# A change to a kernel

A Trainium2 kernel in raw Bass. Each change is traced through the code before it is run; then its result is given, and at the end why.

## The inputs

From the reference program:

~~~python
kernel_name = 'mk_adj_resnorm_d1_adj_1024_871dae'
_drawn_inputs = setup_inputs
def setup_inputs(seed: int = 0):
    np.random.seed(seed)
    _w = jnp.asarray
    def _rec_inputs():
        import jax
        import jax.numpy as jnp
        _gk = jax.random.key(seed)
        x = -0.0002928 + 1 * jax.random.normal(jax.random.fold_in(_gk, 1), (4096, 1024), jnp.float32)
        _a = jax.random.bernoulli(jax.random.fold_in(_gk, 2), 0.00195312, (4096, 4096))
        _af = _a.astype(jnp.float32)
        adj = _af
        return x, adj
    x, adj = _rec_inputs()
    def _L0_gnn_setup():
        import jax, jax.numpy as jnp
        import numpy as np
        N = 4096
        D_IN = 1024
        H = 16
        DH = D_IN // H
        ALPHA = 0.2
        MASK_VAL = -65500.0
        key = jax.random.key(seed)
        ks = jax.random.split(key, 7)
        x = jax.random.normal(ks[0], (N, D_IN), dtype=jnp.float32)
        adj = jax.random.randint(ks[1], (N, N), 0, 2).astype(jnp.float32)
        s = 1.0 / np.sqrt(D_IN)
        W_seq = jax.random.normal(ks[2], (D_IN, D_IN), dtype=jnp.float32) * s
        a1 = jax.random.normal(ks[3], (DH,), dtype=jnp.float32) / np.sqrt(DH)
        a2 = jax.random.normal(ks[4], (DH,), dtype=jnp.float32) / np.sqrt(DH)
        W_out = jax.random.normal(ks[5], (D_IN, D_IN), dtype=jnp.float32) * s
        b_out = jax.random.normal(ks[6], (D_IN,), dtype=jnp.float32) * 0.01
        return {'x': x, 'adj': adj, 'W_seq': W_seq, 'a1': a1, 'a2': a2, 'W_out': W_out, 'b_out': b_out}
    _L0_gnn_all = _L0_gnn_setup()
    _L0_gnn_in = {k: v for k, v in _L0_gnn_all.items() if k in ('W_seq', 'a1', 'a2', 'W_out', 'b_out', )}
    del _L0_gnn_all
    return {
        "x": x,
        "adj": adj,
        "L0_gnn_W_seq": _L0_gnn_in["W_seq"],
        "L0_gnn_a1": _L0_gnn_in["a1"],
        "L0_gnn_a2": _L0_gnn_in["a2"],
        "L0_gnn_W_out": _L0_gnn_in["W_out"],
        "L0_gnn_b_out": _L0_gnn_in["b_out"],
    }
def setup_inputs(seed=0):
    import zlib
    import numpy as np
    out = dict(_drawn_inputs(seed))
    spreads = {}
    factors = {'L0_gnn_b_out': 6.668}
    for name, (base, spread) in spreads.items():
        noise = np.random.default_rng([zlib.crc32(name.encode()), seed]).standard_normal(out[name].shape)
        drawn = base * np.exp(spread * noise) if base else spread * noise
        out[name] = jnp.asarray(drawn.astype(out[name].dtype))
    for name, factor in factors.items():
        out[name] = (out[name] * factor).astype(out[name].dtype)
    return out
~~~

## The kernel

This version passes the check below. Parts that the changes do not touch are left out, as marked.

~~~python
from contextlib import ExitStack
import concourse.bass as bass
from concourse import mybir
ALU = mybir.AluOpType
ACT = mybir.ActivationFunctionType
AX = mybir.AxisListType
F32 = mybir.dt.float32
BF16 = mybir.dt.bfloat16
F16 = mybir.dt.float16
U32 = mybir.dt.uint32
I32 = mybir.dt.int32
P = 128
HEADS = 16
ALPHA = 0.2
EPS = 1e-5
QUARTERS = 4
SLOTS = 24
HARD = SLOTS + 1
GROUP = 4
UNIT = 16
W_LIFT = 1024.0
H_LIFT = 64.0
NOWHERE = 1.0e6
R_IDX, R_VALID, R_A, R_C, R_SELF, R_LONE, R_ALL = 0, SLOTS, 2 * SLOTS, 2 * SLOTS + HEADS, 2 * SLOTS + 2 * HEADS, 2 * SLOTS + 2 * HEADS + 1, 96
def gat_layer(nc, x, adj, w_seq, a1, a2, w_out, b_out, out):
    N, D = x.shape
    NT = N // P
    KT = D // P
    SEQ = D + 2 * HEADS
    ROW = D + HEADS
    seq_d = nc.dram_tensor("seq_scratch", (N, SEQ), F32).ap()
    rec_d = nc.dram_tensor("record_scratch", (N, R_ALL), F32).ap()
    hid_d = nc.dram_tensor("hidden_scratch", (N, ROW), F32).ap()
    outer = ExitStack()
    with outer:
        def keep(name, shape, dt):
            return outer.enter_context(nc.sbuf_tensor(name, shape, dt))
        identf = keep("identf", [P, P], F32)
        identb = keep("identb", [P, P], BF16)
        ones = keep("ones", [P, P], F32)
# ... lines 41 to 45 left out
        with nc.sbuf_tensor("near", [P, GROUP, SEQ], F32) as near:
# ... lines 47 to 50 left out
def project_and_search(nc, x, adj, w_seq, a1, a2, seq_d, identf, identb, ones, slots, degree, N, D, NT, KT, SEQ):
    DH = D // HEADS
    SC = SEQ // 3
    QN = N // QUARTERS
    with ExitStack() as ctx:
        def sb(name, shape, dt):
            return ctx.enter_context(nc.sbuf_tensor(name, shape, dt))
        def ps(name, shape, dt):
            return ctx.enter_context(nc.psum_tensor(name, shape, dt))
        def sem(name):
            return ctx.enter_context(nc.semaphore(name))
# ... lines 62 to 133 left out
        def _(sp):
            sp.dma_start(avec[:, 0, :], a2.partition_broadcast(P)).then_inc(a_in, 16)
            sp.dma_start(avec[:, 1, :], a1.partition_broadcast(P)).then_inc(a_in, 16)
            def loads(t, par, first):
                if not first:
                    sp.wait_ge(x_turned, t - 1)
                sp.dma_start(xin[:, par, :], x[bass.ds(t * P, P), :]).then_inc(x_in[par], 16)
                if not first:
                    sp.wait_ge(is_numbered, t - 1)
                    sp.wait_ge(summed, t - 1)
                sp.dma_start(adj_in[:, par, :], adj[bass.ds(t * P, P), :]).then_inc(adj_arrived[par], 16)
            for k in range(KT):
                sp.dma_start(w[:, k, 0:D], w_seq[k * P:(k + 1) * P, :]).then_inc(w_in[k], 16)
                if k == 0:
                    sp.dma_start(xin[:, 0, :], x[0:P, :]).then_inc(x_in[0], 16)
            sp.dma_start(adj_in[:, 0, :], adj[0:P, :]).then_inc(adj_arrived[0], 16)
            loads(1, 1, True)
            with sp.Fori(1, NT // 2) as tt:
                loads(2 * tt, 0, False)
                loads(2 * tt + 1, 1, False)
# ... lines 154 to 194 left out
            def weights(k):
                dve.wait_ge(w_in[k], 16)
                if k:
                    dve.wait_ge(wa_sum, 2 * k)
                dve.tensor_tensor(wa_tmp[:, 0, :, :], w[:, k, 0:D].rearrange("p (h d) -> p h d", h=HEADS),
                                  avec[:, 0:1, :].broadcast_to([P, HEADS, DH]), ALU.mult).then_inc(a2_mul, 1)
                dve.wait_ge(a1_mul, k + 1)
                dve.wait_ge(a2_mul, k + 1)
                for s in range(2):
                    dve.tensor_reduce(w[:, k, D + s * HEADS:D + (s + 1) * HEADS], wa_tmp[:, s, :, :],
                                      AX.X, ALU.add).then_inc(wa_sum, 1)
                dve.wait_ge(w_high, k + 1)
                dve.scalar_tensor_tensor(w_lo[:, k, :], w[:, k, :], W_LIFT, w_hi[:, k, :],
                                         ALU.mult, ALU.subtract).then_inc(w_split, 1)
# ... lines 209 to 297 left out
def sort_rows(nc, seq_d, rec_d, identf, ones, slots, degree, powers, ctrl, near, N, D, NT, SEQ):
    KEYS = HARD
    KC = KEYS * NT
    HC = KC // 2
    UNITS = N // UNIT
    with ExitStack() as ctx:
        def sb(name, shape, dt):
            return ctx.enter_context(nc.sbuf_tensor(name, shape, dt))
        def ps(name, shape, dt):
            return ctx.enter_context(nc.psum_tensor(name, shape, dt))
        def sem(name):
            return ctx.enter_context(nc.semaphore(name))
# ... lines 310 to 325 left out
        before = sb("before", [P, P], BF16)
# ... lines 327 to 362 left out
        def _(pool):
            pool.iota(self_i[:, :], pattern=[[P, NT]], base=0, channel_multiplier=1).then_inc(consts, 1)
            pool.iota(keys_i[:, :], pattern=[[1, KEYS]], base=1, channel_multiplier=0).then_inc(consts, 1)
            pool.iota(last_i[:, :], pattern=[[P, NT]], base=P - 1, channel_multiplier=0).then_inc(consts, 1)
            pool.iota(units_i[:, :], pattern=[[UNIT, UNITS]], base=0, channel_multiplier=0).then_inc(consts, 1)
            pool.memset(all_b[:, :], 1.0).then_inc(consts, 1)
            pool.memset(record[:, :, R_LONE:R_ALL], 0.0).then_inc(consts, 1)
            pool.wait_ge(consts, 6)
            pool.affine_select(out=before[:, :], in_=all_b[:, :], compare_op=ALU.is_gt, fill=0.0,
                               base=0, pattern=[[1, P]], channel_multiplier=-1).then_inc(consts, 1)
            pool.wait_ge(ranked, 1)
            pool.wait_ge(exp_done, 3)
            for t in range(NT):
                pool.indirect_dma_start(rec_d, bass.IndirectOffsetOnAxis(ap=rank_u[:, t:t + 1], axis=0),
                                        record[:, t, :], None, bounds_check=N - 1).then_inc(scattered, 16)
            pool.wait_ge(scattered, 16 * NT)
        @block.sync
        def _(sp):
            sp.dma_start(scores[:, :, :, :].rearrange("p t s h -> p t (s h)"), seq_v[:, :, D:SEQ]).then_inc(scores_in, 16)
            sp.wait_ge(exp_done, 2)
            sp.dma_start(seq_v[:, :, D:SEQ], powers[:, :, :, :].rearrange("p t s h -> p t (s h)")).then_inc(powers_out, 16)
            sp.wait_ge(powers_out, 16)
# ... lines 385 to 489 left out
        def _(pe):
            pe.wait_ge(step, marks["hot"])
            for b in range(2):
                flat = hot[:, :, :].rearrange("p k t -> p (k t)")[:, b * HC:(b + 1) * HC]
                pe.matmul(pre_ps[:, b, 0:HC], before[:, :], flat, start=True, stop=True)
                mm = pe.matmul(tot_ps[:, b, 0:HC], all_b[:, :], flat, start=True, stop=True)
            mm.then_inc(counted, 1)
            pe.wait_ge(step, marks["part_max"])
            pe.transpose(small_ps[0:HEADS, :], part_max[:, :], identf[:, :]).then_inc(max_turned, 1)
            pe.wait_ge(step, marks["diag_max"])
            pe.matmul(max_ps[:, :], ones[0:HEADS, :], diag_max[:, :], start=True, stop=True).then_inc(max_spread, 1)
        @block.scalar
        def _(act):
            act.wait_ge(step, marks["shifted"])
            act.activation(powers[:, :, 0, :], shifted[:, :, :], ACT.Exp).then_inc(exp_done, 1)
            act.activation(powers[:, :, 1, :], shifted[:, :, :], ACT.Exp, scale=ALPHA).then_inc(exp_done, 1)
            act.wait_ge(step, marks["expo"])
            act.activation(record[:, :, R_A:R_SELF].rearrange("p t (s h) -> p t s h", s=2), expo[:, :, :, :],
                           ACT.Exp).then_inc(exp_done, 1)
def easy_rows(nc, seq_d, rec_d, hid_d, identf, identb, ctrl, near, N, D, NT, SEQ, ROW):
    DH = D // HEADS
    MOST = SLOTS // GROUP
    with ExitStack() as ctx:
        def sb(name, shape, dt):
            return ctx.enter_context(nc.sbuf_tensor(name, shape, dt))
        def sem(name):
            return ctx.enter_context(nc.semaphore(name))
        rec = sb("rec", [P, 2, R_ALL], F32)
        index = sb("index", [P, GROUP], U32)
        both = sb("both", [P, GROUP, 2, HEADS], F32)
        weight = sb("slot_weight", [P, GROUP, HEADS], F32)
        prod = sb("prod", [P, GROUP, D], F32)
        wsum = sb("wsum", [P, 2, HEADS], F32)
        wsum_all = sb("wsum_all", [P, 2, HEADS], F32)
        sumsT = sb("sumsT", [P, 2, D // P, P], F32)
        zero = sb("zero", [P, 512], BF16)
        sums = sb("sums", [P, 2, ROW], F32)
        accT = ctx.enter_context(nc.psum_tensor("accT", [P, 2, D // P, P], F32))
        back_ps = ctx.enter_context(nc.psum_tensor("back_ps", [P, 2, D // P, P], F32))
        rec_in = [sem("rec_in0"), sem("rec_in1")]
        index_ready = sem("index_ready")
        near_in = [sem(f"near_in{s}") for s in range(GROUP)]
        near_done = sem("near_done")
        both_ready = sem("both_ready")
        weight_ready = sem("weight_ready")
        wsum_ready = sem("wsum_ready")
        wsum_final = sem("wsum_final")
        wsum_copied = sem("wsum_copied")
        prod_free = sem("prod_free")
# ... lines 539 to 546 left out
        def tiles(eng, tile):
            tile(0, 0, 0, True)
            tile(1, 0, 1, True)
            with eng.Fori(1, NT // 2) as tt:
                tile(2 * tt, tt, 0, False)
                tile(2 * tt + 1, tt, 1, False)
        def extent(eng, t):
            return (eng.value_load(ctrl[0:1, bass.ds(t, 1)], min_val=1, max_val=MOST),
                    eng.value_load(ctrl[0:1, bass.ds(t + NT, 1)], min_val=0, max_val=MOST * NT))
        @block.sync
        def _(sp):
            def tile(t, tt, par, first):
                if not first:
                    sp.wait_ge(acc_copied, t - 1)
                sp.dma_start(rec[:, par, :], rec_d[bass.ds(t * P, P), :]).then_inc(rec_in[par], 16)
            tiles(sp, tile)
        @block.gpsimd
        def _(pool):
            def tile(t, tt, par, first):
                count, start = extent(pool, t)
                pool.wait_ge(rec_in[par], 16 * (tt + 1))
                pool.sem_inc(carried, 1)
                with pool.Fori(0, count) as u:
                    for s in range(GROUP):
                        n = (start + u) * GROUP + s
                        pool.wait_ge(near_done, n + 1)
                        pool.tensor_copy(index[:, s:s + 1], rec[:, par, bass.ds(u * GROUP + (R_IDX + s), 1)].bitcast(U32)
                                         ).then_inc(index_ready, 1)
                        pool.wait_ge(index_ready, n + 1)
                        pool.sem_inc(carried, 1)
                        pool.indirect_dma_start(near[:, s, :], None, seq_d,
                                                bass.IndirectOffsetOnAxis(ap=index[:, s:s + 1], axis=0),
                                                bounds_check=N - 1, oob_is_err=False).then_inc(near_in[s], 16)
            tiles(pool, tile)
        @block.vector
        def _(dve):
            dve.memset(zero[:, :], 0.0).then_inc(zero_made, 1)
            for s in range(GROUP):
                dve.memset(weight[:, s, :], 0.0).then_inc(near_done, 1)
                dve.memset(prod[:, s, 0:1], 0.0).then_inc(prod_free, 1)
            dve.wait_ge(near_done, GROUP)
            dve.wait_ge(prod_free, GROUP)
            def factors(par, start, u, s, n):
                dve.wait_ge(near_in[s], (start + u + 1) * 16)
                dve.scalar_tensor_tensor(both[:, s, :, :].rearrange("p a h -> p (a h)"), near[:, s, D:SEQ],
                                         rec[:, par, bass.ds(u * GROUP + (R_VALID + s), 1)],
                                         rec[:, par, R_A:R_SELF], ALU.mult, ALU.mult).then_inc(both_ready, 1)
            def weights(s, n):
                dve.wait_ge(both_ready, n + (s + 1))
                dve.tensor_tensor(weight[:, s, :], both[:, s, 0, :], both[:, s, 1, :], ALU.max).then_inc(weight_ready, 1)
            def products(s, n):
                dve.wait_ge(prod_free, n + (s + 1))
                dve.wait_ge(weight_ready, n + (s + 1))
                dve.tensor_tensor(prod[:, s, :].rearrange("p (h d) -> p h d", h=HEADS),
                                  near[:, s, 0:D].rearrange("p (h d) -> p h d", h=HEADS),
                                  weight[:, s, :].rearrange("p (h o) -> p h o", o=1).broadcast_to([P, HEADS, DH]),
                                  ALU.mult).then_inc(near_done, 1)
            def add_weights(par, s, n, t):
                dve.wait_ge(weight_ready, n + (s + 1))
                dve.wait_ge(wsum_ready, n + (s + 1) + t)
                dve.tensor_tensor(wsum[:, par, :], wsum[:, par, :], weight[:, s, :], ALU.add).then_inc(wsum_ready, 1)
            def tile(t, tt, par, first):
                count, start = extent(dve, t)
                if not first:
                    dve.wait_ge(wsum_copied, t - 1)
                dve.memset(wsum[:, par, :], 0.0).then_inc(wsum_ready, 1)
                dve.wait_ge(rec_in[par], 16 * (tt + 1))
                dve.sem_inc(carried, 1)
                with dve.Fori(0, count) as u:
                    n = (start + u) * GROUP
                    factors(par, start, u, 0, n)
                    for s in range(GROUP):
                        weights(s, n)
                        if s < GROUP - 1:
                            factors(par, start, u, s + 1, n)
                        elif GROUP > 1:
                            add_weights(par, s - 1, n, t)
                        products(s, n)
                        if s < GROUP - 2:
                            add_weights(par, s, n, t)
                    add_weights(par, GROUP - 1, n, t)
                dve.wait_ge(wsum_ready, (start + count) * GROUP + t + 1)
                dve.tensor_copy(wsum_all[:, par, :], wsum[:, par, :]).then_inc(wsum_final, 1)
            tiles(dve, tile)
        @block.tensor
        def _(pe):
            pe.wait_ge(zero_made, 1)
            def tile(t, tt, par, first):
# ... lines 635 to 640 left out
                with pe.Fori(0, count) as u:
                    for s in range(GROUP):
                        n = (start + u) * GROUP + s
                        pe.wait_ge(near_done, n + 1 + GROUP)
                        for c in range(D // P):
                            mm = pe.matmul(accT[:, par, c, :], prod[:, s, c * P:(c + 1) * P], identf[:, :],
                                           start=False, stop=False, is_transpose=True, skip_group_check=True)
                        mm.then_inc(prod_free, 1)
                pe.matmul(accT[:, par, 0, 0:HEADS], identb[:, :], zero[:, 0:HEADS], start=False, stop=True,
                          skip_group_check=True).then_inc(acc_done, 1)
            def turn_back(t, par, first):
# ... lines 652 to 654 left out
                for c in range(D // P):
                    mm = pe.transpose(back_ps[:, par, c, :], sumsT[:, par, c, :], identf[:, :])
                mm.then_inc(turned_back, 1)
            tile(0, 0, 0, True)
            tile(1, 0, 1, True)
# ... lines 660 to 671 left out
        def _(act):
            def columns(t, par, first):
                act.wait_ge(acc_done, t + 1)
                if not first:
                    act.wait_ge(turned_back, t - 1)
                act.copy(sumsT[:, par, :, :], accT[:, par, :, :]).then_inc(acc_copied, 1)
            def rows(t, tt, par, first):
                if not first:
                    act.wait_ge(sums_out[par], 16 * tt)
                act.wait_ge(wsum_final, t + 1)
                act.copy(sums[:, par, D:ROW], wsum_all[:, par, :]).then_inc(wsum_copied, 1)
                act.wait_ge(turned_back, t + 1)
                act.copy(sums[:, par, 0:D], back_ps[:, par, :, :].rearrange("p c i -> p (c i)")).then_inc(sums_copied, 1)
                act.wait_ge(sums_copied, t + 1)
                act.wait_ge(wsum_copied, t + 1)
                act.dma_start(hid_d[bass.ds(t * P, P), :], sums[:, par, :]).then_inc(sums_out[par], 16)
            columns(0, 0, True)
            columns(1, 1, True)
            rows(0, 0, 0, True)
            columns(2, 0, False)
            rows(1, 0, 1, True)
            columns(3, 1, False)
            rows(2, 1, 0, False)
            with act.Fori(2, NT // 2) as tt:
                columns(2 * tt, 0, False)
                rows(2 * tt - 1, tt - 1, 1, False)
                columns(2 * tt + 1, 1, False)
                rows(2 * tt, tt, 0, False)
            rows(NT - 1, NT // 2 - 1, 1, False)
            for par in range(2):
                act.wait_ge(sums_out[par], 16 * (NT // 2))
def hard_rows(nc, adj, seq_d, rec_d, hid_d, identf, ones, powers, ctrl, N, D, NT, ROW):
    DH = D // HEADS
    QUAD = 4
    PAIRS = HEADS // 2
    LOADS = HEADS // QUAD
    with ExitStack() as ctx:
        def sb(name, shape, dt):
            return ctx.enter_context(nc.sbuf_tensor(name, shape, dt))
        def ps(name, shape, dt):
            return ctx.enter_context(nc.psum_tensor(name, shape, dt))
        def sem(name):
            return ctx.enter_context(nc.semaphore(name))
        urec = sb("urec", [UNIT, R_ALL], F32)
        uadj = sb("uadj", [UNIT, N], F32)
        uadjT = sb("uadjT", [P, NT, UNIT], F32)
        diag = sb("diag", [UNIT, 2, HEADS, UNIT], F32)
        factor = sb("factor", [P, 2, HEADS, UNIT], F32)
        values = sb("values", [P, 2, NT, QUAD * DH], F32)
        pos = sb("pos_w", [P, NT, 2, UNIT], F32)
        neg = sb("neg_w", [P, NT, 2, UNIT], F32)
        weight = sb("unit_weight", [P, 2, NT, 2, UNIT], F32)
        part_sum = sb("part_sum", [P, HEADS, UNIT], F32)
        sumT = sb("sumT", [P, PAIRS, UNIT], F32)
        uhid = sb("uhid", [UNIT, ROW], F32)
        adjT_ps = ps("uadjT_ps", [P, NT, UNIT], F32)
        factor_ps = ps("factor_ps", [P, 2, HEADS * UNIT], F32)
        pair_ps = ps("pair_ps", [P, 2, 512], F32)
        rows_ps = ps("rows_ps", [UNIT, D], F32)
        total_ps = ps("total_ps", [UNIT, HEADS], F32)
        urec_in = sem("urec_in")
        uadj_in = sem("uadj_in")
        diag_ready = sem("diag_ready")
        lone_fixed = sem("lone_fixed")
        spread = sem("spread")
        turned = sem("turned")
        copied = sem("copied")
        values_in = [sem("values_in0"), sem("values_in1")]
        part_ready = sem("part_ready")
        weight_ready = sem("uweight_ready")
        sum_ready = sem("sum_ready")
        pair_done = sem("pair_done")
        pair_copied = sem("pair_copied")
        unit_turned = sem("unit_turned")
        unit_copied = sem("unit_copied")
        unit_out = sem("unit_out")
        carried = sem("carried_u")
        block = ctx.enter_context(nc.Block())
        seq_v = seq_d.rearrange("(t p) c -> p t c", p=P)
        def number(eng):
            return eng.value_load(ctrl[0:1, 2 * NT:2 * NT + 1], min_val=1, max_val=N // UNIT)
        def first_row(d):
            return d * -UNIT + (N - UNIT)
        @block.sync
        def _(sp):
            count = number(sp)
            with sp.Fori(0, count) as d:
                sp.dma_start(urec[:, :], rec_d[bass.ds(first_row(d), UNIT), :]).then_inc(urec_in, 16)
                for q in range(LOADS):
                    if q >= 2:
                        sp.wait_ge(pair_done, d * PAIRS + (2 * (q - 1) + 2))
                        sp.sem_inc(carried, 1)
                    sp.dma_start(values[:, q % 2, :, :], seq_v[:, :, q * QUAD * DH:(q + 1) * QUAD * DH]
                                 ).then_inc(values_in[q % 2], 16)
                sp.wait_ge(unit_copied, d + 1)
                sp.sem_inc(carried, 1)
                sp.dma_start(hid_d[bass.ds(first_row(d), UNIT), :], uhid[:, :]).then_inc(unit_out, 16)
                sp.wait_ge(unit_out, (d + 1) * 16)
                sp.sem_inc(carried, 1)
        @block.gpsimd
        def _(pool):
            count = number(pool)
            pool.sem_inc(pair_done, 2)
            pool.sem_inc(pair_copied, 2)
            with pool.Fori(0, count) as d:
                pool.wait_ge(urec_in, (d + 1) * 16)
                pool.sem_inc(carried, 1)
                pool.indirect_dma_start(uadj[:, :], None, adj,
                                        bass.IndirectOffsetOnAxis(ap=urec[:, R_SELF:R_SELF + 1].bitcast(U32), axis=0),
                                        bounds_check=N - 1).then_inc(uadj_in, 16)
        @block.vector
        def _(dve):
            count = number(dve)
            with dve.Fori(0, count) as d:
                dve.wait_ge(urec_in, (d + 1) * 16)
                for s, col in enumerate((R_A, R_C)):
                    dve.tensor_tensor(diag[:, s, :, :],
                                      urec[:, col:col + HEADS].rearrange("p (h o) -> p h o", o=1).broadcast_to([UNIT, HEADS, UNIT]),
                                      identf[0:UNIT, 0:UNIT].rearrange("p (o i) -> p o i", o=1).broadcast_to([UNIT, HEADS, UNIT]),
                                      ALU.mult).then_inc(diag_ready, 1)
                dve.wait_ge(uadj_in, (d + 1) * 16)
                dve.tensor_scalar(uadj[:, :], uadj[:, :], urec[:, R_LONE:R_LONE + 1], None, ALU.max).then_inc(lone_fixed, 1)
                dve.wait_ge(spread, d + 1)
                dve.tensor_copy(factor[:, :, :, :].rearrange("p s h i -> p s (h i)"), factor_ps[:, :, :]).then_inc(copied, 1)
                dve.wait_ge(turned, d + 1)
                dve.tensor_copy(uadjT[:, :, :], adjT_ps[:, :, :]).then_inc(copied, 1)
                dve.wait_ge(copied, d * 2 + 2)
                dve.sem_inc(carried, 1)
                with dve.Fori(0, PAIRS // 2) as pp:
                    for b in range(2):
                        pair = 2 * pp + b
                        n = d * (3 * PAIRS) + pair * 3
                        for part, s in ((pos, 0), (neg, 1)):
                            dve.tensor_tensor(part[:, :, :, :],
                                              factor[:, s:s + 1, bass.ds(2 * pair, 2), :].broadcast_to([P, NT, 2, UNIT]),
                                              powers[:, :, s, bass.ds(2 * pair, 2)].rearrange("p t (h o) -> p t h o", o=1
                                                                                              ).broadcast_to([P, NT, 2, UNIT]),
                                              ALU.mult).then_inc(part_ready, 1)
                        dve.wait_ge(part_ready, n + 2)
                        dve.tensor_tensor(pos[:, :, :, :], pos[:, :, :, :], neg[:, :, :, :], ALU.max).then_inc(part_ready, 1)
                        dve.wait_ge(pair_done, d * PAIRS + (pair + 1))
                        dve.wait_ge(part_ready, n + 3)
                        dve.tensor_tensor(weight[:, b, :, :, :], pos[:, :, :, :],
                                          uadjT[:, :, :].rearrange("p t (o i) -> p t o i", o=1).broadcast_to([P, NT, 2, UNIT]),
                                          ALU.mult).then_inc(weight_ready, 1)
                        dve.wait_ge(weight_ready, d * PAIRS + (pair + 1))
                        dve.tensor_reduce(part_sum[:, bass.ds(2 * pair, 2), :],
                                          weight[:, b, :, :, :].rearrange("p t h i -> p h i t"), AX.X, ALU.add
                                          ).then_inc(sum_ready, 1)
        @block.tensor
        def _(pe):
            count = number(pe)
            with pe.Fori(0, count) as d:
                pe.wait_ge(diag_ready, d * 2 + 2)
                for s in range(2):
                    mm = pe.matmul(factor_ps[:, s, :], ones[0:UNIT, :], diag[:, s, :, :].rearrange("p h i -> p (h i)"),
                                   start=True, stop=True)
                mm.then_inc(spread, 1)
                pe.wait_ge(lone_fixed, d + 1)
                pe.sem_inc(carried, 1)
                for j in range(NT):
                    mm = pe.transpose(adjT_ps[:, j, :], uadj[:, j * P:(j + 1) * P],
                                      identf[0:UNIT, 0:UNIT])
                mm.then_inc(turned, 1)
                with pe.Fori(0, LOADS // 2) as qq:
                    for v in range(2):
                        pe.wait_ge(values_in[v], (d * (LOADS // 2) + (qq + 1)) * 16)
                        for b in range(2):
                            pair = qq * 4 + (2 * v + b)
                            pe.wait_ge(weight_ready, d * PAIRS + (pair + 1))
                            pe.wait_ge(pair_copied, d * PAIRS + (pair + 1))
                            for j in range(NT):
                                mm = pe.matmul(pair_ps[:, b, 0:2 * UNIT], values[:, v, j, b * 2 * DH:(b + 1) * 2 * DH],
                                               weight[:, b, j, :, :].rearrange("p h i -> p (h i)"),
                                               start=(j == 0), stop=(j == NT - 1))
                            mm.then_inc(pair_done, 1)
                pe.wait_ge(sum_ready, (d + 1) * PAIRS)
                for h in range(HEADS):
                    pe.matmul(total_ps[:, h:h + 1], part_sum[:, h, :], ones[:, 0:1], start=True, stop=True)
                pe.wait_ge(pair_copied, d * PAIRS + (PAIRS + 2))
                for c in range(PAIRS):
                    mm = pe.transpose(rows_ps[:, c * P:(c + 1) * P], sumT[:, c, :], identf[:, :])
                mm.then_inc(unit_turned, 1)
        @block.scalar
        def _(act):
            count = number(act)
            with act.Fori(0, count) as d:
                with act.Fori(0, PAIRS // 2) as pp:
                    for b in range(2):
                        pair = 2 * pp + b
                        act.wait_ge(pair_done, d * PAIRS + (pair + 3))
                        for h in range(2):
                            cp = act.copy(sumT[h * DH:(h + 1) * DH, bass.ds(pair, 1), :],
                                          pair_ps[h * DH:(h + 1) * DH, b, h * UNIT:(h + 1) * UNIT].rearrange("p (o i) -> p o i", o=1))
                        cp.then_inc(pair_copied, 1)
                act.wait_ge(unit_turned, d + 1)
                act.copy(uhid[:, 0:D], rows_ps[:, :])
                act.copy(uhid[:, D:ROW], total_ps[:, :]).then_inc(unit_copied, 1)
def output_layer(nc, x, w_out, b_out, rec_d, hid_d, out, identf, N, D, NT, KT, ROW):
    DH = D // HEADS
    CH = D // 512
    with ExitStack() as ctx:
        def sb(name, shape, dt):
            return ctx.enter_context(nc.sbuf_tensor(name, shape, dt))
        def sem(name):
            return ctx.enter_context(nc.semaphore(name))
# ... lines 878 to 895 left out
        pos = sb("pos", [P, 2, D], F32)
# ... lines 897 to 900 left out
        hT_ps = ctx.enter_context(nc.psum_tensor("hT_ps", [P, KT, P], F32))
        z_ps = ctx.enter_context(nc.psum_tensor("z_ps", [P, 2, CH, 512], F32))
# ... lines 903 to 933 left out
        def _(sp):
            sp.dma_start(bias[:, :], b_out.partition_broadcast(P)).then_inc(b_in, 16)
            sp.dma_start(own[:, :, :], rec_d[:, R_SELF:R_ALL].bitcast(U32).rearrange("(t p) c -> p t c", p=P)).then_inc(own_in, 16)
            def load(t, par, first):
                if not first:
                    sp.wait_ge(normalised, t - 1)
                sp.dma_start(hid[:, par, :], hid_d[bass.ds(t * P, P), :]).then_inc(hid_in[par], 16)
            load(0, 0, True)
            load(1, 1, True)
            for k in range(KT):
                sp.dma_start(w[:, k, :], w_out[k * P:(k + 1) * P, :]).then_inc(w_in[k], 16)
            with sp.Fori(1, NT // 2) as tt:
                for par in range(2):
                    load(2 * tt + par, par, False)
# ... lines 948 to 1054 left out
        def _(act):
            def tile(t, par, first):
                act.wait_ge(neg_ready, t + 1)
                if not first:
                    act.wait_ge(y_ready, t - 1)
                act.activation(e[:, par, :], neg[:, par, :], ACT.Exp).then_inc(exp_ready, 1)
            def high(t, par, first):
                act.wait_ge(h_turned, t + 1)
                if not first:
                    act.wait_ge(z_done, t - 1)
                act.activation(hT_hi[:, par, :, :], hT_ps[:, :, :], ACT.Copy, scale=H_LIFT).then_inc(hT_high, 1)
            for k in range(KT):
                act.wait_ge(w_in[k], 16)
                act.activation(w_hi[:, k, :], w[:, k, :], ACT.Copy, scale=W_LIFT).then_inc(w_high, 1)
            high(0, 0, True)
            high(1, 1, True)
            tile(0, 0, True)
            high(2, 0, False)
            tile(1, 1, True)
            high(3, 1, False)
            with act.Fori(1, NT // 2 - 1) as tt:
                tile(2 * tt, 0, False)
                high(2 * tt + 2, 0, False)
                tile(2 * tt + 1, 1, False)
                high(2 * tt + 3, 1, False)
            tile(NT - 2, 0, False)
            tile(NT - 1, 1, False)
# ... lines 1082 to 1136 left out
_INS = ["x", "adj", "L0_gnn_W_seq", "L0_gnn_a1", "L0_gnn_a2", "L0_gnn_W_out", "L0_gnn_b_out"]
def kernel(**inputs):
# ... lines 1139 to 1143 left out
    for name in _INS:
        a = np.ascontiguousarray(inputs[name])
        arrays[f"in_{name}_dram"] = a
        args.append(nc.dram_tensor(f"in_{name}_dram", a.shape, mybir.dt.from_np(a.dtype), kind="ExternalInput").ap())
    shape = inputs["x"].shape
    args.append(nc.dram_tensor("out_0_dram", shape, F32, kind="ExternalOutput").ap())
# ... lines 1150 to 1153 left out
~~~

## The check

Each version is built for the chip and then run in the instruction-level simulator with its race detector on. The run must end, and the outputs must be finite and agree with the reference within bounds. A version can fail by a data race, a semaphore race, a deadlock, NaN or inf, wrong values, a read of memory that it has not written, or a refusal by the build. The simulator fills memory that was never written with NaN and refuses most reads of bytes that still belong to an earlier tile.

## Change 1, to the kernel above

~~~diff
--- before.py
+++ after.py
@@ -509,6 +509,8 @@
 def easy_rows(nc, seq_d, rec_d, hid_d, identf, identb, ctrl, near, N, D, NT, SEQ, ROW):
     DH = D // HEADS
     MOST = SLOTS // GROUP
+    DVE_HEADS = 3 * HEADS // 4
+    DVE_D = DVE_HEADS * DH
     with ExitStack() as ctx:
         def sb(name, shape, dt):
             return ctx.enter_context(nc.sbuf_tensor(name, shape, dt))
@@ -520,7 +522,7 @@
         weight = sb("slot_weight", [P, GROUP, HEADS], F32)
         prod = sb("prod", [P, GROUP, D], F32)
         wsum = sb("wsum", [P, 2, HEADS], F32)
-        wsum_all = sb("wsum_all", [P, 2, HEADS], F32)
+        wsum_all = sb("wsum_all", [P, NT, HEADS], F32)
         sumsT = sb("sumsT", [P, 2, D // P, P], F32)
         zero = sb("zero", [P, 512], BF16)
         sums = sb("sums", [P, 2, ROW], F32)
@@ -530,6 +532,7 @@
         index_ready = sem("index_ready")
         near_in = [sem(f"near_in{s}") for s in range(GROUP)]
         near_done = sem("near_done")
+        act_done = sem("act_done")
         both_ready = sem("both_ready")
         weight_ready = sem("weight_ready")
         wsum_ready = sem("wsum_ready")
@@ -570,6 +573,7 @@
                     for s in range(GROUP):
                         n = (start + u) * GROUP + s
                         pool.wait_ge(near_done, n + 1)
+                        pool.wait_ge(act_done, n + 1)
                         pool.tensor_copy(index[:, s:s + 1], rec[:, par, bass.ds(u * GROUP + (R_IDX + s), 1)].bitcast(U32)
                                          ).then_inc(index_ready, 1)
                         pool.wait_ge(index_ready, n + 1)
@@ -583,50 +587,37 @@
             dve.memset(zero[:, :], 0.0).then_inc(zero_made, 1)
             for s in range(GROUP):
                 dve.memset(weight[:, s, :], 0.0).then_inc(near_done, 1)
+                dve.memset(both[:, s, :, :], 0.0).then_inc(act_done, 1)
                 dve.memset(prod[:, s, 0:1], 0.0).then_inc(prod_free, 1)
             dve.wait_ge(near_done, GROUP)
+            dve.wait_ge(act_done, GROUP)
             dve.wait_ge(prod_free, GROUP)
-            def factors(par, start, u, s, n):
-                dve.wait_ge(near_in[s], (start + u + 1) * 16)
-                dve.scalar_tensor_tensor(both[:, s, :, :].rearrange("p a h -> p (a h)"), near[:, s, D:SEQ],
-                                         rec[:, par, bass.ds(u * GROUP + (R_VALID + s), 1)],
-                                         rec[:, par, R_A:R_SELF], ALU.mult, ALU.mult).then_inc(both_ready, 1)
-            def weights(s, n):
-                dve.wait_ge(both_ready, n + (s + 1))
-                dve.tensor_tensor(weight[:, s, :], both[:, s, 0, :], both[:, s, 1, :], ALU.max).then_inc(weight_ready, 1)
-            def products(s, n):
-                dve.wait_ge(prod_free, n + (s + 1))
-                dve.wait_ge(weight_ready, n + (s + 1))
-                dve.tensor_tensor(prod[:, s, :].rearrange("p (h d) -> p h d", h=HEADS),
-                                  near[:, s, 0:D].rearrange("p (h d) -> p h d", h=HEADS),
-                                  weight[:, s, :].rearrange("p (h o) -> p h o", o=1).broadcast_to([P, HEADS, DH]),
-                                  ALU.mult).then_inc(near_done, 1)
-            def add_weights(par, s, n, t):
-                dve.wait_ge(weight_ready, n + (s + 1))
-                dve.wait_ge(wsum_ready, n + (s + 1) + t)
-                dve.tensor_tensor(wsum[:, par, :], wsum[:, par, :], weight[:, s, :], ALU.add).then_inc(wsum_ready, 1)
             def tile(t, tt, par, first):
                 count, start = extent(dve, t)
-                if not first:
-                    dve.wait_ge(wsum_copied, t - 1)
                 dve.memset(wsum[:, par, :], 0.0).then_inc(wsum_ready, 1)
                 dve.wait_ge(rec_in[par], 16 * (tt + 1))
                 dve.sem_inc(carried, 1)
                 with dve.Fori(0, count) as u:
-                    n = (start + u) * GROUP
-                    factors(par, start, u, 0, n)
                     for s in range(GROUP):
-                        weights(s, n)
-                        if s < GROUP - 1:
-                            factors(par, start, u, s + 1, n)
-                        elif GROUP > 1:
-                            add_weights(par, s - 1, n, t)
-                        products(s, n)
-                        if s < GROUP - 2:
-                            add_weights(par, s, n, t)
-                    add_weights(par, GROUP - 1, n, t)
+                        n = (start + u) * GROUP + s
+                        dve.wait_ge(near_in[s], (start + u + 1) * 16)
+                        dve.scalar_tensor_tensor(both[:, s, :, :].rearrange("p a h -> p (a h)"), near[:, s, D:SEQ],
+                                                 rec[:, par, bass.ds(u * GROUP + (R_VALID + s), 1)],
+                                                 rec[:, par, R_A:R_SELF], ALU.mult, ALU.mult).then_inc(both_ready, 1)
+                        dve.wait_ge(both_ready, n + 1)
+                        dve.wait_ge(act_done, n + 1)
+                        dve.tensor_tensor(weight[:, s, :], both[:, s, 0, :], both[:, s, 1, :], ALU.max).then_inc(weight_ready, 1)
+                        dve.wait_ge(prod_free, n + 1)
+                        dve.wait_ge(weight_ready, n + 1)
+                        dve.tensor_tensor(prod[:, s, 0:DVE_D].rearrange("p (h d) -> p h d", h=DVE_HEADS),
+                                          near[:, s, 0:DVE_D].rearrange("p (h d) -> p h d", h=DVE_HEADS),
+                                          weight[:, s, 0:DVE_HEADS].rearrange("p (h o) -> p h o", o=1
+                                                                              ).broadcast_to([P, DVE_HEADS, DH]),
+                                          ALU.mult).then_inc(near_done, 1)
+                        dve.wait_ge(wsum_ready, n + 1 + t)
+                        dve.tensor_tensor(wsum[:, par, :], wsum[:, par, :], weight[:, s, :], ALU.add).then_inc(wsum_ready, 1)
                 dve.wait_ge(wsum_ready, (start + count) * GROUP + t + 1)
-                dve.tensor_copy(wsum_all[:, par, :], wsum[:, par, :]).then_inc(wsum_final, 1)
+                dve.tensor_copy(wsum_all[:, bass.ds(t, 1), :], wsum[:, par:par + 1, :]).then_inc(wsum_final, 1)
             tiles(dve, tile)
         @block.tensor
         def _(pe):
@@ -642,6 +633,7 @@
                     for s in range(GROUP):
                         n = (start + u) * GROUP + s
                         pe.wait_ge(near_done, n + 1 + GROUP)
+                        pe.wait_ge(act_done, n + 1 + GROUP)
                         for c in range(D // P):
                             mm = pe.matmul(accT[:, par, c, :], prod[:, s, c * P:(c + 1) * P], identf[:, :],
                                            start=False, stop=False, is_transpose=True, skip_group_check=True)
@@ -679,24 +671,41 @@
                 if not first:
                     act.wait_ge(sums_out[par], 16 * tt)
                 act.wait_ge(wsum_final, t + 1)
-                act.copy(sums[:, par, D:ROW], wsum_all[:, par, :]).then_inc(wsum_copied, 1)
+                act.copy(sums[:, par:par + 1, D:ROW], wsum_all[:, bass.ds(t, 1), :]).then_inc(wsum_copied, 1)
                 act.wait_ge(turned_back, t + 1)
                 act.copy(sums[:, par, 0:D], back_ps[:, par, :, :].rearrange("p c i -> p (c i)")).then_inc(sums_copied, 1)
                 act.wait_ge(sums_copied, t + 1)
                 act.wait_ge(wsum_copied, t + 1)
                 act.dma_start(hid_d[bass.ds(t * P, P), :], sums[:, par, :]).then_inc(sums_out[par], 16)
+            def products(t):
+                count, start = extent(act, t)
+                with act.Fori(0, count) as u:
+                    for s in range(GROUP):
+                        n = (start + u) * GROUP + s
+                        act.wait_ge(weight_ready, n + 1)
+                        act.wait_ge(prod_free, n + 1)
+                        for h in range(DVE_HEADS, HEADS):
+                            m = act.activation(prod[:, s, h * DH:(h + 1) * DH], near[:, s, h * DH:(h + 1) * DH], ACT.Copy,
+                                               scale=weight[:, s, h:h + 1])
+                        m.then_inc(act_done, 1)
+            products(0)
+            products(1)
             columns(0, 0, True)
+            products(2)
             columns(1, 1, True)
             rows(0, 0, 0, True)
+            products(3)
             columns(2, 0, False)
             rows(1, 0, 1, True)
-            columns(3, 1, False)
-            rows(2, 1, 0, False)
             with act.Fori(2, NT // 2) as tt:
+                products(2 * tt)
+                columns(2 * tt - 1, 1, False)
+                rows(2 * tt - 2, tt - 1, 0, False)
+                products(2 * tt + 1)
                 columns(2 * tt, 0, False)
                 rows(2 * tt - 1, tt - 1, 1, False)
-                columns(2 * tt + 1, 1, False)
-                rows(2 * tt, tt, 0, False)
+            columns(NT - 1, 1, False)
+            rows(NT - 2, NT // 2 - 1, 0, False)
             rows(NT - 1, NT // 2 - 1, 1, False)
             for par in range(2):
                 act.wait_ge(sums_out[par], 16 * (NT // 2))
@@ -704,6 +713,9 @@
     DH = D // HEADS
     QUAD = 4
     PAIRS = HEADS // 2
+    PIECES = P // UNIT
+    PT = NT // PIECES
+    QUAD_P = 32
     LOADS = HEADS // QUAD
     with ExitStack() as ctx:
         def sb(name, shape, dt):
@@ -713,23 +725,29 @@
         def sem(name):
             return ctx.enter_context(nc.semaphore(name))
         urec = sb("urec", [UNIT, R_ALL], F32)
-        uadj = sb("uadj", [UNIT, N], F32)
+        piece_i = sb("piece_i", [P, 2], I32)
+        piece = sb("piece", [P, 1], F32)
+        of_row = sb("of_row", [P, 2], F32)
+        piece_at = sb("piece_at", [P, 1], U32)
+        uadj = sb("uadj", [P, PT * P], F32)
         uadjT = sb("uadjT", [P, NT, UNIT], F32)
         diag = sb("diag", [UNIT, 2, HEADS, UNIT], F32)
         factor = sb("factor", [P, 2, HEADS, UNIT], F32)
         values = sb("values", [P, 2, NT, QUAD * DH], F32)
         pos = sb("pos_w", [P, NT, 2, UNIT], F32)
         neg = sb("neg_w", [P, NT, 2, UNIT], F32)
-        weight = sb("unit_weight", [P, 2, NT, 2, UNIT], F32)
+        weight = sb("unit_weight", [P, 2, NT, 2, QUAD_P], F32)
         part_sum = sb("part_sum", [P, HEADS, UNIT], F32)
-        sumT = sb("sumT", [P, PAIRS, UNIT], F32)
         uhid = sb("uhid", [UNIT, ROW], F32)
-        adjT_ps = ps("uadjT_ps", [P, NT, UNIT], F32)
+        adjT_ps = ps("uadjT_ps", [P, PT, UNIT, PIECES], F32)
         factor_ps = ps("factor_ps", [P, 2, HEADS * UNIT], F32)
-        pair_ps = ps("pair_ps", [P, 2, 512], F32)
-        rows_ps = ps("rows_ps", [UNIT, D], F32)
+        pair_ps = ps("pair_ps", [2 * QUAD_P, 2, 512], F32)
         total_ps = ps("total_ps", [UNIT, HEADS], F32)
         urec_in = sem("urec_in")
+        of_row_in = sem("of_row_in")
+        piece_made = sem("piece_made")
+        piece_ready = sem("piece_ready")
+        weight_clear = sem("weight_clear")
         uadj_in = sem("uadj_in")
         diag_ready = sem("diag_ready")
         lone_fixed = sem("lone_fixed")
@@ -742,12 +760,13 @@
         sum_ready = sem("sum_ready")
         pair_done = sem("pair_done")
         pair_copied = sem("pair_copied")
-        unit_turned = sem("unit_turned")
+        totalled = sem("totalled")
         unit_copied = sem("unit_copied")
         unit_out = sem("unit_out")
         carried = sem("carried_u")
         block = ctx.enter_context(nc.Block())
         seq_v = seq_d.rearrange("(t p) c -> p t c", p=P)
+        adj_pieces = adj.rearrange("n (q c) -> (n q) c", q=PIECES)
         def number(eng):
             return eng.value_load(ctrl[0:1, 2 * NT:2 * NT + 1], min_val=1, max_val=N // UNIT)
         def first_row(d):
@@ -756,6 +775,8 @@
         def _(sp):
             count = number(sp)
             with sp.Fori(0, count) as d:
+                sp.dma_start(of_row[:, :], rec_d[bass.ds(first_row(d), UNIT), R_SELF:R_SELF + 2].rearrange("i (o c) -> i o c", o=1
+                             ).broadcast_to([UNIT, PIECES, 2])).then_inc(of_row_in, 16)
                 sp.dma_start(urec[:, :], rec_d[bass.ds(first_row(d), UNIT), :]).then_inc(urec_in, 16)
                 for q in range(LOADS):
                     if q >= 2:
@@ -771,18 +792,28 @@
         @block.gpsimd
         def _(pool):
             count = number(pool)
+            pool.iota(piece_i[:, :], pattern=[[0, 2]], base=0, channel_multiplier=1).then_inc(piece_made, 1)
             pool.sem_inc(pair_done, 2)
             pool.sem_inc(pair_copied, 2)
             with pool.Fori(0, count) as d:
-                pool.wait_ge(urec_in, (d + 1) * 16)
+                pool.wait_ge(piece_ready, d + 1)
                 pool.sem_inc(carried, 1)
-                pool.indirect_dma_start(uadj[:, :], None, adj,
-                                        bass.IndirectOffsetOnAxis(ap=urec[:, R_SELF:R_SELF + 1].bitcast(U32), axis=0),
-                                        bounds_check=N - 1).then_inc(uadj_in, 16)
+                pool.indirect_dma_start(uadj[:, :], None, adj_pieces,
+                                        bass.IndirectOffsetOnAxis(ap=piece_at[:, 0:1], axis=0),
+                                        bounds_check=N * PIECES - 1).then_inc(uadj_in, 16)
         @block.vector
         def _(dve):
             count = number(dve)
+            dve.memset(weight[:, :, :, :, :], 0.0).then_inc(weight_clear, 1)
+            dve.wait_ge(piece_made, 1)
+            dve.tensor_scalar(piece_i[:, 1:2], piece_i[:, 0:1], PIECES - 1, None, ALU.bitwise_and)
+            dve.drain()
+            dve.tensor_copy(piece[:, :], piece_i[:, 1:2])
+            dve.drain()
             with dve.Fori(0, count) as d:
+                dve.wait_ge(of_row_in, (d + 1) * 16)
+                dve.scalar_tensor_tensor(piece_at[:, :], of_row[:, 0:1].bitcast(U32), float(PIECES), piece[:, :],
+                                         ALU.mult, ALU.add).then_inc(piece_ready, 1)
                 dve.wait_ge(urec_in, (d + 1) * 16)
                 for s, col in enumerate((R_A, R_C)):
                     dve.tensor_tensor(diag[:, s, :, :],
@@ -790,11 +821,12 @@
                                       identf[0:UNIT, 0:UNIT].rearrange("p (o i) -> p o i", o=1).broadcast_to([UNIT, HEADS, UNIT]),
                                       ALU.mult).then_inc(diag_ready, 1)
                 dve.wait_ge(uadj_in, (d + 1) * 16)
-                dve.tensor_scalar(uadj[:, :], uadj[:, :], urec[:, R_LONE:R_LONE + 1], None, ALU.max).then_inc(lone_fixed, 1)
+                dve.tensor_scalar(uadj[:, :], uadj[:, :], of_row[:, 1:2], None, ALU.max).then_inc(lone_fixed, 1)
                 dve.wait_ge(spread, d + 1)
                 dve.tensor_copy(factor[:, :, :, :].rearrange("p s h i -> p s (h i)"), factor_ps[:, :, :]).then_inc(copied, 1)
                 dve.wait_ge(turned, d + 1)
-                dve.tensor_copy(uadjT[:, :, :], adjT_ps[:, :, :]).then_inc(copied, 1)
+                dve.tensor_copy(uadjT[:, :, :].rearrange("p (q c) i -> p q c i", q=PIECES),
+                                adjT_ps[:, :, :, :].rearrange("p c i q -> p q c i")).then_inc(copied, 1)
                 dve.wait_ge(copied, d * 2 + 2)
                 dve.sem_inc(carried, 1)
                 with dve.Fori(0, PAIRS // 2) as pp:
@@ -811,16 +843,17 @@
                         dve.tensor_tensor(pos[:, :, :, :], pos[:, :, :, :], neg[:, :, :, :], ALU.max).then_inc(part_ready, 1)
                         dve.wait_ge(pair_done, d * PAIRS + (pair + 1))
                         dve.wait_ge(part_ready, n + 3)
-                        dve.tensor_tensor(weight[:, b, :, :, :], pos[:, :, :, :],
+                        dve.tensor_tensor(weight[:, b, :, :, 0:UNIT], pos[:, :, :, :],
                                           uadjT[:, :, :].rearrange("p t (o i) -> p t o i", o=1).broadcast_to([P, NT, 2, UNIT]),
                                           ALU.mult).then_inc(weight_ready, 1)
                         dve.wait_ge(weight_ready, d * PAIRS + (pair + 1))
                         dve.tensor_reduce(part_sum[:, bass.ds(2 * pair, 2), :],
-                                          weight[:, b, :, :, :].rearrange("p t h i -> p h i t"), AX.X, ALU.add
+                                          weight[:, b, :, :, 0:UNIT].rearrange("p t h i -> p h i t"), AX.X, ALU.add
                                           ).then_inc(sum_ready, 1)
         @block.tensor
         def _(pe):
             count = number(pe)
+            pe.wait_ge(weight_clear, 1)
             with pe.Fori(0, count) as d:
                 pe.wait_ge(diag_ready, d * 2 + 2)
                 for s in range(2):
@@ -829,9 +862,9 @@
                 mm.then_inc(spread, 1)
                 pe.wait_ge(lone_fixed, d + 1)
                 pe.sem_inc(carried, 1)
-                for j in range(NT):
-                    mm = pe.transpose(adjT_ps[:, j, :], uadj[:, j * P:(j + 1) * P],
-                                      identf[0:UNIT, 0:UNIT])
+                for c in range(PT):
+                    mm = pe.transpose(adjT_ps[:, c, :, :].rearrange("p i q -> p (i q)"), uadj[:, c * P:(c + 1) * P],
+                                      identf[:, :])
                 mm.then_inc(turned, 1)
                 with pe.Fori(0, LOADS // 2) as qq:
                     for v in range(2):
@@ -841,17 +874,14 @@
                             pe.wait_ge(weight_ready, d * PAIRS + (pair + 1))
                             pe.wait_ge(pair_copied, d * PAIRS + (pair + 1))
                             for j in range(NT):
-                                mm = pe.matmul(pair_ps[:, b, 0:2 * UNIT], values[:, v, j, b * 2 * DH:(b + 1) * 2 * DH],
-                                               weight[:, b, j, :, :].rearrange("p h i -> p (h i)"),
+                                mm = pe.matmul(pair_ps[:, b, 0:2 * DH], weight[:, b, j, :, :].rearrange("p h i -> p (h i)"),
+                                               values[:, v, j, b * 2 * DH:(b + 1) * 2 * DH],
                                                start=(j == 0), stop=(j == NT - 1))
                             mm.then_inc(pair_done, 1)
                 pe.wait_ge(sum_ready, (d + 1) * PAIRS)
                 for h in range(HEADS):
-                    pe.matmul(total_ps[:, h:h + 1], part_sum[:, h, :], ones[:, 0:1], start=True, stop=True)
-                pe.wait_ge(pair_copied, d * PAIRS + (PAIRS + 2))
-                for c in range(PAIRS):
-                    mm = pe.transpose(rows_ps[:, c * P:(c + 1) * P], sumT[:, c, :], identf[:, :])
-                mm.then_inc(unit_turned, 1)
+                    mm = pe.matmul(total_ps[:, h:h + 1], part_sum[:, h, :], ones[:, 0:1], start=True, stop=True)
+                mm.then_inc(totalled, 1)
         @block.scalar
         def _(act):
             count = number(act)
@@ -861,11 +891,10 @@
                         pair = 2 * pp + b
                         act.wait_ge(pair_done, d * PAIRS + (pair + 3))
                         for h in range(2):
-                            cp = act.copy(sumT[h * DH:(h + 1) * DH, bass.ds(pair, 1), :],
-                                          pair_ps[h * DH:(h + 1) * DH, b, h * UNIT:(h + 1) * UNIT].rearrange("p (o i) -> p o i", o=1))
+                            cp = act.copy(uhid[:, bass.ds(pair * (2 * DH) + h * DH, DH)],
+                                          pair_ps[h * QUAD_P:h * QUAD_P + UNIT, b, h * DH:(h + 1) * DH])
                         cp.then_inc(pair_copied, 1)
-                act.wait_ge(unit_turned, d + 1)
-                act.copy(uhid[:, 0:D], rows_ps[:, :])
+                act.wait_ge(totalled, d + 1)
                 act.copy(uhid[:, D:ROW], total_ps[:, :]).then_inc(unit_copied, 1)
 def output_layer(nc, x, w_out, b_out, rec_d, hid_d, out, identf, N, D, NT, KT, ROW):
     DH = D // HEADS
~~~

### Trace

1. Diff inventory, in order.
 - `easy_rows`: `DVE_HEADS` = 12, `DVE_D` = 768. `wsum_all` becomes [P, 32, 16]. New semaphore `act_done`.
 - Pool adds a wait on `act_done`.
 - DVE: `both` memsets increment `act_done`, the slot loop is straightened, the `wsum_copied` wait goes, and products cover columns 0:768.
 - PE adds an `act_done` wait.
 - ACT gains `products(t)` on columns 768:1024 and a new call order.
 - `hard_rows`: `PIECES` = 8, `PT` = 4. `uadj` becomes [128, 512], gathered through `piece_at` from `adj_pieces`. `adjT_ps` becomes [P, 4, 16, 8]. `weight` is padded to 32 columns per head. The pair matmul swaps operands, so `pair_ps` is [64, 2, 512]. `sumT`, `rows_ps` and `unit_turned` go; `totalled` comes.

2. `act_done` counts. Four memsets give 4, and DVE waits for 4 before anything sets `weight_ready`, so ACT increments only after all four. At n = 0 Pool waits for 1, which only a memset can meet. At n = 4 Pool and DVE wait for 5, which is ACT's product 0, the previous reader of slot 0. PE at n waits `n + 1 + GROUP`: 5 at n = 0, ACT's first product. Each wait names one increment.

3. Slot reuse. Can DVE overwrite `weight[:, s, :]` while ACT still reads it as `scale`? `dve.wait_ge(act_done, n + 1)` precedes the max, so product n-4 is complete. DVE's own product n-4 was waited for by Pool through `near_done` before the gather that DVE sees in `near_in[s]`. Its add n-4 was passed by the `wsum_ready` wait of slot n-3. `near[:, s, :]` is refilled only after both `near_done` and `act_done` reach n+1. `prod` is guarded on both writers by `prod_free >= n + 1`, and PE needs both semaphores before reading all 1024 columns. ACT has no `near_in` wait, but `weight_ready` follows DVE's wait on it.

4. Removed waits. The `weight_ready` wait before the add is covered by the one before the product. The `wsum_copied` wait guarded `wsum_all[:, par]`; each tile now has its own row, so no row is rewritten. It also stood before the memset of `wsum[:, par]`, read by the copy of tile t-2. Is that memset now loose? Tile t-1's final wait on `wsum_ready` needs an add issued after that copy on the same queue. The Trainium skill calls VectorE's queue strict FIFO, so that add's increment covers the copy before it, and the memset comes after the wait. The count before the first add of tile t is n adds plus t+1 memsets, equal to `n + 1 + t`.

5. ACT order. SP loads `rec` for t after `acc_copied >= t - 1`, that is `columns(t-2)`. Sequence: products 0, 1; columns 0; products 2; columns 1; rows 0; products 3; columns 2; rows 1. Products 2 follow columns 0 and products 3 follow columns 1. Trip tt = 2: products 4 (columns 2 done), columns 3, rows 2, products 5, columns 4, rows 3. Last trip tt = 15: products 30, columns 29, rows 28, products 31, columns 30, rows 29; the tail does columns 31, rows 30, rows 31. Every tile appears once, and `rows(2, 1, 0)` still waits `sums_out[0]` at 16.

6. Does PE's own order fit? Its calls after `tile(1, 0, 1, True)` and its waits at the start of a tile are left out. The old ACT order (columns 1, rows 0, columns 2, rows 1) fits turn_back(0), tile 2, turn_back(1), tile 3, and under that order products 2 before columns 1 is fine. If turn_back(1) came before tile 2, a long tile 2 would stall. The printed lines do not show this.

7. ACT operands: an SBUF source, an SBUF destination and a [P, 1] F32 `scale`, which the Trainium skill's ScalarE page lists as a legal pointer operand. ACT's `extent` is the same helper that DVE and Pool call.

8. Piece indices. `iota` with pattern [[0, 2]] puts p in both columns; `& 7` gives q. Drains separate the AND, the copy to `piece` and the loop. `of_row` receives 16 rows each repeated 8 times, 256 elements, into [128, 2], so partition i*8+q holds row i's `R_SELF` and `R_LONE`. The source is [16, 8, 2] and the destination [128, 2]; counts agree, and a repeated source is allowed. Whether the builder insists on equal ranks is not shown. `piece_at` = self*8+q, at most 32767, exact in fp32, and `bounds_check` is 32767.

9. Transpose mapping. Column c*128+j of partition i*8+q is adj[self_i, q*512+c*128+j], so the node tile is q*4+c. The copy writes `uadjT` viewed as "p (q c) i" from "p c i q" as "p q c i": correct. `adjT_ps` is 4*16*8*4 = 2048 B, one bank. Banks: 1 + 1 + 2 + 1 = 5. `uadj` falls by 14336 B while `weight` grows by 8192 B.

10. Pair matmul. lhsT is 64 columns (2 heads by 32), moving is 128 columns, output [64, 128]. Are the padding columns 16:32 written? The memset of all of `weight` runs first, and PE waits `weight_clear`. Row h*32+i, columns h*64:(h+1)*64 is head 2*pair+h. ACT reads partitions 0 or 32, 16 wide, and writes `uhid` columns pair*128+h*64. For qq = 1, v = 1, b = 1: pair 7, `values` quad 3, heads 14 and 15.

11. `uhid` is now written early in trip d. Can that overtake the store of trip d-1? `pair_done` for pair 0 needs `values_in[0]`, whose load SP issues only after `unit_out >= d*16`. That closes it. `pair_ps` reuse: `pair_copied >= 8d + pair + 1`; at d = 1, pair 0, the value 9 is two initial plus seven copies, so pair 6 is out of bank 0.

12. Removed `unit_turned` and `pair_copied` PAIRS+2: `sumT` and `rows_ps` are gone, and the `total_ps` copy, which `unit_turned` also ordered, now waits for `totalled`. `totalled` is on the last of 16 matmuls, and PE completes in order. ACT's last copy carries `unit_copied` after all pair copies on its FIFO. `of_row`, `urec` and `piece_at` are reloaded only behind `unit_out` and `uadj_in`. Pool dropped its `urec_in` wait because it no longer reads `urec`.

13. Weighing: no printed access is unordered, no count is off and no index is wrong. The riskiest new access is ACT's early write of `uhid`, closed by SP's `unit_out` wait ahead of the `values` loads. Left over are the builder's view of the `of_row` DMA shapes and PE's unseen order, neither of which is a shown fault. The forecast is a pass.

Verdict before the run: it passes the check (chance of passing: 77 in 100).

### Result

The version passed the check.

## Why change 1 passed

A near version deadlocked:

~~~text
DeadlockException: Deadlock detected!
simulate(): machine quiescent with 6 timeline(s) still parked — deadlock:
  Core 0: ACT waits for DVE, DVE waits for ACT.
  The program has branches, so an instruction said to be still to come may never run.
  Core 0: ACT is stuck at I-3112 (EventSemaphore, just before kernel.py:690): weight_ready (Sem152) is 8 and must be >= 9. DVE I-2153 (TensorTensor, kernel.py:611) would add 1, but comes 10 instructions after I-2119, where DVE is stuck; 7 more instructions would add to it.
[cut]
~~~

From that version to this one:

~~~diff
--- before.py
+++ after.py
@@ -523,5 +523,5 @@
         prod = sb("prod", [P, GROUP, D], F32)
         wsum = sb("wsum", [P, 2, HEADS], F32)
-        wsum_all = sb("wsum_all", [P, 2, HEADS], F32)
+        wsum_all = sb("wsum_all", [P, NT, HEADS], F32)
         sumsT = sb("sumsT", [P, 2, D // P, P], F32)
         zero = sb("zero", [P, 512], BF16)
@@ -595,6 +595,4 @@
             def tile(t, tt, par, first):
                 count, start = extent(dve, t)
-                if not first:
-                    dve.wait_ge(wsum_copied, t - 1)
                 dve.memset(wsum[:, par, :], 0.0).then_inc(wsum_ready, 1)
                 dve.wait_ge(rec_in[par], 16 * (tt + 1))
@@ -620,5 +618,5 @@
                         dve.tensor_tensor(wsum[:, par, :], wsum[:, par, :], weight[:, s, :], ALU.add).then_inc(wsum_ready, 1)
                 dve.wait_ge(wsum_ready, (start + count) * GROUP + t + 1)
-                dve.tensor_copy(wsum_all[:, par, :], wsum[:, par, :]).then_inc(wsum_final, 1)
+                dve.tensor_copy(wsum_all[:, bass.ds(t, 1), :], wsum[:, par:par + 1, :]).then_inc(wsum_final, 1)
             tiles(dve, tile)
         @block.tensor
@@ -674,5 +672,5 @@
                     act.wait_ge(sums_out[par], 16 * tt)
                 act.wait_ge(wsum_final, t + 1)
-                act.copy(sums[:, par, D:ROW], wsum_all[:, par, :]).then_inc(wsum_copied, 1)
+                act.copy(sums[:, par:par + 1, D:ROW], wsum_all[:, bass.ds(t, 1), :]).then_inc(wsum_copied, 1)
                 act.wait_ge(turned_back, t + 1)
                 act.copy(sums[:, par, 0:D], back_ps[:, par, :, :].rearrange("p c i -> p (c i)")).then_inc(sums_copied, 1)
~~~

The easiest place to break is the new ACT order. ACT now multiplies for tile t, so `products(2)` waits for DVE's weights of tile 2, and it stands before `rows(0, 0, 0, True)`, which increments `wsum_copied`.

The near version kept `dve.wait_ge(wsum_copied, t - 1)` at the head of each DVE tile. At t = 2 that asks for 1, which only `rows(0, ...)` gives. ACT reaches it after `products(2)`, which needs tile 2's weights: a cycle.

The message fits. `weight_ready` is 8 and must be 9, which is `act.wait_ge(weight_ready, n + 1)` at n = 8. Eight slots are two trips of four. DVE meets the `wsum_copied` wait first at tile 2, and every tile takes at least one trip (`min_val=1`), so with DVE at that wait tiles 0 and 1 took one each and ACT stands in tile 2. The DVE wait at I-2119 is cut from the message, but the `wsum_copied` wait is the only wait that the diff removes, and without it the run ends.

This version removes that wait. What makes the removal safe is `wsum_all` with NT rows, written at `bass.ds(t, 1)`: no row is written twice, so DVE need not wait for ACT's copy. The deciding rule, that an engine stays at an unmet wait and cannot reach its own later increment, shows in the message.

On a chip. No chip run of this version is shown, and a pass in the simulator leaves that open.

The trace in hindsight. The forecast was right. Step 4 decided it, by tying the removed wait to one `wsum_all` row per tile. The recounts of `act_done`, `wsum_ready`, `pair_copied`, the five banks and the 14336 B and 8192 B all hold.

The gap is one of reasoning: step 4 treats the removal only as a question of overwriting, and step 5 tests ACT's order only against SP's `rec` load. Neither asks whether DVE may wait for `rows(t - 2)` while ACT is in `products(t)`, the cycle that stopped the near version.

Step 6 rested on left-out PE lines and step 8 left open the builder's view of unequal ranks. The pass settles both for this build and simulator.

To carry over. When work for tile t moves onto an engine ahead of its own drain of tile t-2, check that the engine producing the input of that work does not wait for that drain. If such a wait is removed, check that the buffer it guarded is no longer reused, or that another wait already orders its reuse.
